# A change to a kernel

A Trainium2 kernel in raw Bass. Each change is traced through the code before it is run; then its result is given, and at the end why.

## The inputs

The reference program's inputs, by name, type and shape:

~~~text
x: float32 [16, 112, 256]
ctx_1024: float32 [16, 375, 256]
mask_BxS2_bf1: bool [16, 375]
mask_1x1xSxS2_ik1: int32 [1, 1, 112, 375]
g_xattn: float32 [4]
g_ffn: float32 [4]
L0_xattn_wq: float32 [256, 256]
L0_xattn_bq: float32 [256]
L0_xattn_wk: float32 [256, 256]
L0_xattn_bk: float32 [256]
L0_xattn_wv: float32 [256, 256]
L0_xattn_bv: float32 [256]
L0_xattn_ln_g: float32 [256]
L0_xattn_ln_b: float32 [256]
L0_xattn_kan_base_w: float32 [256, 256]
L0_xattn_kan_spline_w: float32 [256, 256, 8]
L0_xattn_kan_spline_scaler: float32 [256, 256]
L0_ffn_Wq: float32 [256, 256]
L0_ffn_routers: float32 [255, 256]
L0_ffn_leaf_keys: float32 [256, 256]
L0_ffn_leaf_values: float32 [256, 256]
L0_ffn_Wout_w: float32 [256, 256]
L0_ffn_Wout_b: float32 [256]
L1_xattn_Wq: float32 [1024, 256]
L1_xattn_Wkv: float32 [2048, 256]
L1_xattn_Wout: float32 [256, 1024]
L1_xattn_b_out: float32 [256]
L1_ffn_w1: float32 [8, 256, 128]
L1_ffn_b1: float32 [8, 128]
L1_ffn_w2: float32 [8, 128, 256]
L1_ffn_b2: float32 [8, 256]
L1_ffn_centroids: float32 [8, 256]
L1_ffn_w_route: float32 [8, 256]
L2_xattn_Wq: float32 [256, 256]
L2_xattn_bq: float32 [256]
L2_xattn_Wk: float32 [256, 256]
L2_xattn_bk: float32 [256]
L2_xattn_Wv: float32 [256, 256]
L2_xattn_bv: float32 [256]
L2_xattn_Wo: float32 [256, 256]
L2_xattn_bo: float32 [256]
L2_ffn_ln_w: float32 [256]
L2_ffn_Wg: float32 [256, 8]
L2_ffn_bg: float32 [8]
L2_ffn_W1a: float32 [8, 256, 1024]
L2_ffn_b1a: float32 [8, 1024]
L2_ffn_W1b: float32 [8, 256, 1024]
L2_ffn_b1b: float32 [8, 1024]
L2_ffn_W2: float32 [8, 1024, 256]
L2_ffn_b2: float32 [8, 256]
L3_xattn_Wq: float32 [256, 256]
L3_xattn_bq: float32 [256]
L3_xattn_Wk: float32 [256, 256]
L3_xattn_bk: float32 [256]
L3_xattn_Wv: float32 [256, 256]
L3_xattn_bv: float32 [256]
L3_xattn_Wo: float32 [256, 256]
L3_xattn_bo: float32 [256]
L3_ffn_w1: float32 [8, 704, 256]
L3_ffn_w2: float32 [8, 256, 704]
L3_ffn_w3: float32 [8, 704, 256]
L3_ffn_new_w1: float32 [1, 704, 256]
L3_ffn_new_w2: float32 [1, 256, 704]
L3_ffn_new_w3: float32 [1, 704, 256]
L3_ffn_gate_weight: float32 [8, 256]
L3_ffn_new_gate_weight: float32 [1, 256]
L3_ffn_gate_bias: float32 [1]
~~~

## The kernel

This version passes the check below. Parts that the changes do not touch are left out, as marked.

~~~python
from contextlib import ExitStack
import numpy as np
import concourse.bass as bass
from concourse import mybir
F32 = mybir.dt.float32
U8 = mybir.dt.uint8
I32 = mybir.dt.int32
ALU = mybir.AluOpType
ACT = mybir.ActivationFunctionType
AX = mybir.AxisListType
P = 128
B, S, D, SK = 16, 112, 256, 375
DC = D // P
KC = 3
KT = SK // KC
EPS = 1e-5
FLT_MAX = float(np.finfo(np.float32).max)
class Signal:
    def __init__(self, new, name, per):
        self.sem, self.per = new(name), per
    def at(self, b, k=0):
        return b * self.per + (k + 1)
# ... lines 23 to 38 left out
class Core:
    def __init__(self, nc, dram, stack):
        self.nc, self.dram, self.stack = nc, dram, stack
        sb = lambda n, s: stack.enter_context(nc.sbuf_tensor(n, s, F32))
        self.x_all = sb("x_all", [S, B, D])
        self.row_stats = sb("row_stats", [S, B, 6])
        self.ident = sb("ident", [P, P])
        self.ones = sb("ones", [1, P])
        self.minus_half = sb("minus_half", [S, 1])
        self.gates = sb("gates", [S, 8])
        self.spent, self.current = ExitStack(), ExitStack()
        self.spent_sems, self.current_sems = [], []
        self.requested = []
        self.attention_room = Arena(self, "attention_room", 4 * DC * 1024 + 2 * D + 2 * DC * SK)
        self.net_room = Arena(self, "net_room", DC * 1024 + 8 * D + 8)
        self.route_room = Arena(self, "route_room", 1024)
    def new_signals(self, tag):
        self.spent.close()
        self.spent, self.spent_sems = self.current, self.current_sems
        self.current, self.current_sems = ExitStack(), []
        def new(name):
            sem = self.current.enter_context(self.nc.semaphore(f"{tag}_{name}"))
            self.current_sems.append(sem)
            return sem
        return lambda name, per: Signal(new, name, per)
    def inverse_root(self, pool, t):
        return pool.tensor_tensor(t, t, self.minus_half[:].unsqueeze(1).to_broadcast(list(t.shape)), ALU.pow)
    def lasting(self, name):
        return Signal(lambda n: self.stack.enter_context(self.nc.semaphore(n)), name, 1)
    def request(self, loads, signal):
        self.requested += [(dst, src, signal.sem) for dst, src in loads]
    def load_requested(self, sp):
        for dst, src, sem in self.requested:
# ... lines 72 to 74 left out
        for sem in self.spent_sems:
            pool.sem_clear(sem)
class Arena:
    def __init__(self, core, name, width):
        self.room, self.used = core.stack.enter_context(core.nc.sbuf_tensor(name, [P, width], F32)), 0
# ... lines 80 to 88 stand in the diff
            return part
        return part.rearrange(f"p ({' '.join(letters)}) -> p {' '.join(letters)}", **dict(zip(letters, dims)))
class Norm:
    def __init__(self, core, sb, sig, parts=(B,)):
        self.core = core
        self.mv, self.rstd = sb("mv", [S, B, 2]), sb("rstd", [S, B, 1])
        self.s_mv, self.s_var = sig("ln_mv", 1), sig("ln_var", 1)
        self.ready = sig("rstd_ready", 1).sem
        self.parts = [slice(sum(parts[:k]), sum(parts[:k + 1])) for k in range(len(parts))]
    def on_vector(self, dve):
        for part in self.parts:
            for b in range(part.start, part.stop):
                dve.bn_aggr(self.mv[:, b, :], self.core.row_stats[:, b, :]).then_inc(self.s_mv.sem, 1)
            dve.wait_ge(self.s_mv.sem, part.stop)
            dve.tensor_scalar(self.rstd[:, part], self.mv[:, part, 1:2], EPS, None, ALU.add).then_inc(self.s_var.sem, 1)
    def on_gpsimd(self, pool):
        for k, part in enumerate(self.parts):
            pool.wait_ge(self.s_var.sem, k + 1)
            self.core.inverse_root(pool, self.rstd[:, part]).then_inc(self.ready, 1)
def sub_names(ctx, nc, stage):
    sb = lambda n, s, d=F32: ctx.enter_context(nc.sbuf_tensor(f"{stage}_{n}", s, d))
    ps = lambda n, s, d=F32: ctx.enter_context(nc.psum_tensor(f"{stage}_{n}", s, d))
    return sb, ps
# ... lines 112 to 131 left out
BANKS, TURNS = 3, 3
ROPE_COS, ROPE_SIN, ROPE_SUM, ROPE_STEPS = 0, 1, 2, 3
PARTNERS = [p // 16 * 16 + (p + 8) % 16 for p in range(32)]
LAG = {"k": 1, "v": 1, "xT": 1, "q": 1, "qtok": 1, "rt": 0, "turn": 0, "out": -1,
# ... lines 136 to 141 left out
def attention_stage(core, layer, heads, hd, scale, rope=False, mask=None, kan=False, moe=None):
    nc, dram = core.nc, core.dram
    x_all, ident, gate = core.x_all, core.ident, core.gates[:, layer:layer + 1]
# ... lines 145 to 149 left out
    NG = heads // GH
# ... lines 151 to 180 left out
        sb, ps = sub_names(ctx, nc, tag)
        room = core.attention_room.start()
# ... lines 183 to 212 left out
        s_small, s_w = core.lasting(f"{tag}_small_in"), core.lasting(f"{tag}_weights_in")
        s_ctx = [core.lasting(f"{tag}_ctx_in{i}") for i in range(2)]
        for part, signal in ((small, s_small), (weights, s_w)):
# ... lines 216 to 226 left out
        sig = core.new_signals(tag)
        stats, mv = sb("stats", [S, 6]), sb("mv", [S, 2])
        rstd = sb("rstd", [S, 1])
        xn = sb("xn", [S, D])
        xT = sb("xT", [P, DC, S])
# ... lines 232 to 277 left out
        s_ln = sig("ln_steps", 3)
        s_pow = sig("rstd_ready", 1)
        s_xn = sig("xn_ready", 1)
# ... lines 281 to 283 left out
        s_turned = sig("pT_in_psum", TURNS * NG)
# ... lines 285 to 293 left out
        s_rexp, s_rt, s_rtc = sig("rinv_spread", 1), sig("rinv_turned", 1), sig("rinv_copied", 1)
        s_zero = sig("zeroed", 1)
# ... lines 296 to 932 left out
                    def done(ins, k):
                        ins.then_inc(s_k1.sem, 1)
                        hold(s_k1.sem, s_k1.at(b, k))
# ... lines 936 to 1077 left out
    core.x_rest_in = core.lasting("x_rest_in")
    s_in = core.stack.enter_context(nc.semaphore("x_in"))
# ... lines 1080 to 1101 left out
def tree_stage(core):
    nc, dram, x_all, ident = core.nc, core.dram, core.x_all, core.ident
    gate = core.gates[:, 4:5]
    LEVELS = 8
    M = 2 ** LEVELS
    PAIRS = B // 2
    with ExitStack() as ctx:
        sb, ps = sub_names(ctx, nc, "f0")
        room = core.net_room.start()
        wq, routers = room([P, DC, D]), room([P, DC, M - 1])
        leaves, wout, borow = room([P, DC, M]), room([P, DC, D]), room([S, D])
        loads = [(wq[:], dram["L0f_wq"]), (routers[:], dram["L0f_routersT"]), (leaves[:], dram["L0f_leavesT"]),
                 (wout[:], dram["L0f_woutT"]), (borow[:], dram["L0f_bout"].to_broadcast([S, D]))]
        s_w = core.lasting("f0_weights_in")
        core.request(loads, s_w)
        yield
        sig = core.new_signals("f0")
        norm_x = Norm(core, sb, sig, (2, B - 2))
        route_w, leaf_w = sb("route_w", [P, DC, M - 1]), sb("leaf_w", [P, DC, D])
        xn = sb("xn", [S, 2, 2, D])
        xT, leafT = sb("xT", [P, DC, 2, S]), sb("leafT", [P, 2, DC, 2, S])
# ... lines 1123 to 1125 left out
        x_ps, l_ps = ps("x_ps", [P, DC, 2, P]), ps("l_ps", [P, DC, 2, P])
        r_ps, y_ps = ps("r_ps", [S, 2, D]), ps("y_ps", [S, 2, 2, D])
        s_wps, s_wsb = sig("weights_multiplied", 1), sig("weights_copied", 1)
        s_xn, s_xps, s_xT = sig("xn_ready", 2), sig("x_turned", 1), sig("xT_ready", 1)
# ... lines 1130 to 1133 left out
        with nc.Block() as block:
# ... lines 1135 to 1232 left out
            def _(dve):
# ... lines 1234 to 1240 left out
                def tree(g):
# ... lines 1242 to 1245 left out
                    for level in range(LEVELS):
# ... lines 1247 to 1254 left out
                        else:
                            ins = dve.tensor_tensor(below, paths[level - 1][:].unsqueeze(3)
# ... lines 1257 to 1267 left out
                dve.wait_ge(s_w.sem, 16 * len(loads))
                dve.tensor_scalar(borow[:], borow[:], gate, None, ALU.mult).then_inc(s_bias.sem, 1)
                dve.wait_ge(norm_x.ready, 1)
                normed(0)
                dve.wait_ge(norm_x.ready, 2)
                normed(1)
                for t in range(PAIRS + 4):
                    if 0 <= t - 4 < PAIRS:
                        update(t - 4)
                    if t + 2 < PAIRS:
# ... lines 1278 to 1298 stand in the diff
    name = lambda n: f"L{layer}f_{n}"
    gate = core.gates[:, 4 + layer:5 + layer]
    dense = layer == 1
    RMS_EPS = float(np.finfo(np.float32).eps)
    with ExitStack() as ctx:
        sb, ps = sub_names(ctx, nc, tag)
        room = core.route_room.start()
        wg = room([P, DC, E])
        loads = [(wg[:], dram[name("gateT")])]
# ... lines 1308 to 1310 left out
        else:
            T, LIMITS = Plan.tiles_for(E), -(-B * S // Plan.SLOTS)
            bg = room([1, E])
            number, below = room([S, E]), room([S, S])
            limits, before, tile_no = room([S, LIMITS]), room([S, E * E]), room([1, T])
            slot_no, first_no = room([S, P]), room([S, T])
            token, spare = room([S, B]), room([P, 1])
# ... lines 1318 to 1320 left out
                      (tile_no[:], dram[f"tile_no{E}"]), (slot_no[:], dram["slot_no"].to_broadcast([S, P])),
# ... lines 1322 to 1326 left out
        s_w = core.lasting(f"{tag}_weights_in")
        core.request(loads, s_w)
        yield
        if dense:
            moe.xT_all = xT_all = moe.stack.enter_context(nc.sbuf_tensor("xT_all", [P, DC, B, S], F32))
            moe.mix = mix = moe.stack.enter_context(nc.sbuf_tensor("mix", [S, B, E], F32))
        else:
            moe.plan = plan = Plan(core, moe.stack, layer, E)
        sig = core.new_signals(tag)
# ... lines 1336 to 1342 left out
            share = sb("share", [S, 2, B])
            kept = sb("kept", [S, B, D])
            slot_i, low_i = sb("slot_i", [S, 2 * B], I32), sb("low_i", [S, 2 * B], I32)
            low, high = sb("low", [S, 2 * B]), sb("high", [S, 2 * B])
            in_tile, at_slot = sb("in_tile", [S, 2 * B, 3, T]), sb("at_slot", [S, 2 * B, P])
            unused = sb("unused", [P, T])
            table_ps = ps("table_ps", [P, 512])
            at, place = sb("at", [S, B, 8], mybir.dt.uint32), sb("place", [S, B, 8])
            every_one = sb("every_one", [S, S])
            chosen = sb("chosen", [S, 2, B, E])
            total_a, total_b = sb("total_a", [S, 2 * B, E]), sb("total_b", [S, 2 * B, E])
            over, tiles_of = sb("over", [S, E, LIMITS]), sb("tiles_of", [S, E])
            earlier, first, ends = sb("earlier", [S, E, E]), sb("first", [S, E]), sb("ends", [S, E])
            passed, slot_f = sb("passed", [1, T, E]), sb("slot_f", [S, 2 * B])
            expert_f = sb("expert_f", [1, T])
            count_ps = ps("count_ps", [S, 2, 512])
        norm_x = Norm(core, sb, sig)
        mv, rstd, rms = norm_x.mv, norm_x.rstd, sb("rms", [S, B, 1])
        xn, xT = sb("xn", [S, 2, D]), sb("xT", [P, 2, DC, S])
        logits = sb("logits", [S, B, E])
        best, total = sb("best", [S, B, 8]), sb("total", [S, B])
        x_ps, l_ps = ps("x_ps", [P, 2, 512]), ps("l_ps", [S, 2, 512])
# ... lines 1365 to 1367 left out
        s_xn = sig("xn_ready", 1)
        s_rms, s_rms_root, s_l1 = sig("rms_steps", 1), sig("rms_root", 1), sig("route_part", 1)
        x_copies = DC if layer == 2 else 1
        s_xps, s_xT, s_all = sig("x_turned", 1), sig("xT_ready", x_copies), sig("x_kept", 1)
        s_lps, s_l, s_tick = sig("logits_done", 1), sig("logits_copied", 1), sig("tick", 0)
        s_cos = sig("cosine_part", 1)
        s_rt, s_to_act, s_act = sig("route_steps", 1), sig("for_scalar", 1), sig("scalar_done", 1)
        s_mps, s_m, s_yps, s_y = sig("mix_turned", 1), sig("mixT_ready", 1), sig("bias_done", 1), sig("bias_added", 1)
        s_mix = sig("mix_ready", 1)
        s_chosen, s_count, s_kept = sig("chosen_ready", 1), sig("counts_done", 1), sig("rows_stored", 1)
        s_spots, s_table = sig("spots_ready", 1), sig("table_done", 1)
# ... lines 1379 to 1417 left out
                def score(b, par):
                    pe.wait_ge(s_xT.sem, s_xT.at(b, x_copies - 1))
                    if has(b, 2):
                        pe.wait_ge(s_l.sem, s_l.at(b - 2))
                    for c in range(DC):
                        mm = pe.matmul(l_ps[:, par, 0:E], xT[:, par, c, :], wg[:, c, :], start=(c == 0),
                                       stop=(cosine and c == DC - 1))
                    if cosine:
                        for c in range(DC):
                            mm = pe.matmul(l_ps[:, par, 8:16], xT[:, par, c, :], cnT[:, c, :], start=(c == 0),
                                           stop=(c == DC - 1))
                    else:
                        mm = pe.matmul(l_ps[:, par, 0:E], ones[0:1, 0:S], bg[:], start=False, stop=True)
                    mm.then_inc(s_lps.sem, 1)
# ... lines 1432 to 1531 left out
                def apply(b, par):
                    if dense and has(b, 2):
                        dve.wait_ge(s_xps.sem, s_xps.at(b - 2))
                    dve.tensor_scalar(row_of(b, par), x_all[:, b, :], mv[:, b, 0:1], by[:, b, :],
                                      ALU.subtract, ALU.mult).then_inc(s_xn.sem, 1)
# ... lines 1537 to 1557 left out
                def done(ins):
                    steps[0] += 1
                    ins.then_inc(s_rt.sem, 1)
                    dve.wait_ge(s_rt.sem, steps[0])
# ... lines 1562 to 1661 left out
GB = B // G
GN = GB * S
def small_experts_stage(core, moe):
    nc, dram, x_all = core.nc, core.dram, core.x_all
    E = 8
    with ExitStack() as ctx:
        sb, ps = sub_names(ctx, nc, "e1")
        room = core.net_room.start()
        w1, b1, w2 = room([P, DC, E * P]), room([P, E]), room([P, E, D])
        loads = [(w1, "L1f_w1"), (b1, "L1f_b1"), (w2, "L1f_w2")]
        s_w = core.lasting("e1_weights_in")
# ... lines 1673 to 1675 left out
        sig = core.new_signals("e1")
        hid = sb("hid", [P, 2, GN])
        u_ps = ps("u_ps", [P, 2, 512])
        y_ps = ps("y_ps", [S, 2, GB, D])
# ... lines 1680 to 1682 left out
        with nc.Block() as block:
# ... lines 1684 to 1717 left out
            def _(act):
# ... lines 1719 to 1728 left out
            def _(dve):
                def body(g):
                    for e in range(E):
                        dve.wait_ge(s_down.sem, s_down.at(g, e))
                        for t in range(GB):
                            b = g * GB + t
                            if e > 0:
                                dve.wait_ge(s_y.sem, s_y.at(g, (e - 1) * GB + t))
                            dve.scalar_tensor_tensor(out=x_all[:, b, :], in0=y_ps[:, e % 2, t, :],
                                                     scalar=mix[:, b, e:e + 1], in1=x_all[:, b, :],
# ... lines 1739 to 1761 stand in the diff
        parts = [slice(P - r, P) for r in rows]
        up_loads, down_loads = [(w1, "w1"), (w3, "w3")], [(w2, "w2")]
# ... lines 1764 to 1782 stand in the diff
        s_result = sig("result_stored", 1)
        s_tick = [sig(f"tick{i}", 0) for i in range(2)]
# ... lines 1785 to 1796 left out
        def down_weights_in(eng, t, par):
            eng.wait_ge(s_down_w[par].sem, half(t, par) * (len(down_loads) + biased))
# ... lines 1799 to 1808 stand in the diff
                def add(t):
                    pool.wait_ge(s_y.sem, s_y.at(t))
                    if t >= 1:
# ... lines 1812 to 1819 stand in the diff
                    if t + 2 < T:
                        gather(t + 2)
                    add(t)
# ... lines 1823 to 1830 stand in the diff
                        sp.wait_ge(s_up.sem, s_up.at(t - 2, FC - 1))
                        sp.sem_inc(s_tick[0].sem, 1)
                    for dst, what in up_loads:
                        sp.dma_start(dst[:, par], dram[name(what)][e]).then_inc(s_up_w[par].sem, 16)
                    if has(t, 2):
                        sp.wait_ge(s_y.sem, s_y.at(t - 2))
                        sp.sem_inc(s_tick[0].sem, 1)
                    for dst, what in down_loads:
                        sp.dma_start(dst[:, par], dram[name(what)][e]).then_inc(s_down_w[par].sem, 16)
                    if biased:
                        sp.dma_start(b2[:, par], dram[name("b2")][bass.ds(e, 1), :].to_broadcast([P, D]))\
# ... lines 1842 to 1849 stand in the diff
                    for b in range(B):
                        sp.dma_start(x_all[:, b, :], plan.sums[b * S:(b + 1) * S, :]).then_inc(s_back.sem, 16)
                else:
                    sp.dma_start(out.rearrange("b s d -> (b s) d").rearrange("(p c) d -> p (c d)", p=P),
                                 plan.sums[0:B * S, :].rearrange("(p c) d -> p (c d)", p=P)).then_inc(s_result.sem, 16)
# ... lines 1855 to 1877 stand in the diff
                    down_weights_in(pe, t, par)
                    if has(t, 2):
# ... lines 1880 to 1889 left out
                    down(t, par)
                turn(0, 0)
# ... lines 1892 to 1905 stand in the diff
                    for f in range(FC):
                        r, i = rows[f], (par * FC + f) % RING
                        act.wait_ge(s_up.sem, s_up.at(t, f))
                        if has(t, 1) or f >= RING:
                            act.wait_ge(s_hid.sem, s_hid.at(t, f) - RING)
                        act.activation(silu[parts[f], i, :], ab_ps[0:r, i, 0:SLOTS], ACT.Silu,
                                       bias=b1[0:r, par, f:f + 1] if biased else 0.0).then_inc(s_silu.sem, 1)
                    if next_tile(t):
                        copy_xT(t + 1)
                    if biased:
                        if has(t, 2):
                            act.wait_ge(s_y.sem, s_y.at(t - 2))
# ... lines 1918 to 1930 stand in the diff
                    for f in range(FC):
                        r, i = rows[f], (par * FC + f) % RING
# ... lines 1933 to 1944 left out
                    part = plan.part[:, bass.ds(t, 1)]
# ... lines 1946 to 1949 left out
                            .then_inc(s_y.sem, 1)
                    else:
# ... lines 1952 to 1958 stand in the diff
def flamingo(nc, dram, out):
    with ExitStack() as stack:
        core = Core(nc, dram, stack)
        moe = [None] + [Moe() for _ in range(3)]
        todo = [
            attention_stage(core, 0, heads=8, hd=32, scale=D ** -0.5, kan=True),
            tree_stage(core),
            attention_stage(core, 1, heads=16, hd=64, scale=64 ** -0.5, mask="keys"),
# ... lines 1967 to 1977 stand in the diff
        for i, stage in enumerate(todo):
            if i + 1 < len(todo):
# ... lines 1980 to 1982 left out
def host_layout(inputs):
    get = lambda n: np.asarray(inputs[n])
    def chunks(a):
# ... lines 1986 to 1991 stand in the diff
        "gates": np.concatenate([get("g_xattn"), get("g_ffn")]).reshape(1, 8),
        "ident": np.eye(P, dtype=np.float32),
# ... lines 1994 to 2000 left out
        "spare": (np.arange(P, dtype=np.float32) + B * S + 1).reshape(P, 1),
        "numbers8": np.arange(8, dtype=np.float32).reshape(1, 8),
# ... lines 2003 to 2011 stand in the diff
    o["L0x_bqrow"], o["L0x_bvrow"] = row(get("L0_xattn_bq")), row(get("L0_xattn_bv"))
    o["L0x_ln_g"], o["L0x_ln_b"] = col(get("L0_xattn_ln_g")), col(get("L0_xattn_ln_b"))
# ... lines 2014 to 2028 left out
    for layer in (2, 3):
# ... lines 2030 to 2036 left out
    inv_freq = np.float32(1.0) / np.float32(10000.0) ** (np.arange(0, 16, 2, dtype=np.float32) / np.float32(16))
    freqs = np.arange(SK, dtype=np.float32)[None, :] * inv_freq[np.arange(P) % 8][:, None]
# ... lines 2039 to 2045 stand in the diff
    o["L2f_w2"] = per_expert(get("L2_ffn_W2"))
# ... lines 2047 to 2053 stand in the diff
    o["L3f_w3"] = per_expert(w3[:, :, :5 * P])
    padded = np.zeros((w2.shape[0], 6 * P, D), np.float32)
    padded[:, :5 * P], padded[:, -(P // 2):] = w2[:, :5 * P], w2[:, 5 * P:]
    o["L3f_w2"] = per_expert(padded)
    return {k: np.ascontiguousarray(a) for k, a in o.items()}
def kernel(**inputs):
# ... lines 2060 to 2063 left out
    dram = {k[3:]: nc.dram_tensor(k, a.shape, mybir.dt.from_np(a.dtype), kind="ExternalInput").ap()
# ... lines 2065 to 2069 left out
~~~

## The check

Each version is built for the chip and then run in the instruction-level simulator with its race detector on. The run must end, and the outputs must be finite and agree with the reference within bounds. A version can fail by a data race, a semaphore race, a deadlock, NaN or inf, wrong values, a read of memory that it has not written, or a refusal by the build. The simulator fills memory that was never written with NaN and refuses most reads of bytes that still belong to an earlier tile. The race detector takes semaphore waits and drains, with what follows from them, as order. Queue order serves between TensorE's matmuls and transposes, except in the row-tile case below; on another engine it does not order a compute instruction's write after an earlier compute instruction's read, whatever the distance. It also counts as data races, when nothing orders them, two engines on one PSUM bank and 32-partition quadrant, reads included; two matmuls from different row tiles of one tiling mode into one bank and quadrant; and two Pool instructions in which different Q7 cores both read or both write the same 16 partitions, the cores being counted from each operand's start partition. A wait on an engine's compute instruction covers its earlier compute instructions. Most reads of SBUF or PSUM bytes last written under another tensor's name are refused, padding included.

## Change 1, to the kernel above

~~~diff
--- before.py
+++ after.py
@@ -80,9 +80,14 @@
     def start(self):
         self.used = 0
         return self.take
+    def lend(self):
+        other = Arena.__new__(Arena)
+        other.room, other.used = self.room, 0
+        return other.take
     def take(self, shape):
         rows, *dims = shape
         begin, self.used = self.used, self.used + int(np.prod(dims))
+        assert self.used <= self.room.shape[1]
         part = self.room[0:rows, begin:self.used]
         letters = "abc"[:len(dims)]
         if len(dims) == 1:
@@ -1278,21 +1283,6 @@
                         normed(t + 2)
                     if 0 <= t - 1 < PAIRS:
                         tree(t - 1)
-class Plan:
-    SLOTS = P
-    PAIRS = 2 * B * S
-    @classmethod
-    def tiles_for(cls, E):
-        return (cls.PAIRS + E * (cls.SLOTS - 1)) // cls.SLOTS
-    def __init__(self, core, ctx, layer, E):
-        T = self.tiles = self.tiles_for(E)
-        sb = lambda n, s, d=F32: ctx.enter_context(core.nc.sbuf_tensor(f"p{layer}_{n}", s, d))
-        self.expert = sb("expert", [1, T], I32)
-        self.take, self.put = sb("take", [P, T], mybir.dt.uint32), sb("put", [P, T], mybir.dt.uint32)
-        self.part = sb("part", [P, T])
-        dram = lambda n, rows: core.nc.dram_tensor(f"p{layer}_{n}", (rows, D), F32, kind="Internal").ap()
-        self.rows, self.sums = dram("rows", B * S), dram("sums", B * S + P)
-SPOTS = 8
 def route_stage(core, layer, E, moe):
     nc, dram, x_all, ident, ones = core.nc, core.dram, core.x_all, core.ident, core.ones
     tag = f"r{layer}"
@@ -1739,23 +1729,76 @@
                                                      op0=ALU.mult, op1=ALU.add).then_inc(s_y.sem, 1)
                 groups(dve, body)
     moe.stack.close()
-def experts_stage(core, layer, E, F, moe, out=None):
+class Plan:
+    SLOTS = P
+    PAIRS = 2 * B * S
+    @classmethod
+    def tiles_for(cls, E):
+        return (cls.PAIRS + E * (cls.SLOTS - 1)) // cls.SLOTS
+    def __init__(self, core, sb, layer, E):
+        T = self.tiles = self.tiles_for(E)
+        self.expert = sb("expert", [1, T], I32)
+        self.take, self.put = sb("take", [P, T], mybir.dt.uint32), sb("put", [P, T], mybir.dt.uint32)
+        self.part = sb("part", [P, T])
+        dram = lambda n, rows: core.nc.dram_tensor(f"p{layer}_{n}", (rows, D), F32, kind="Internal").ap()
+        self.rows, self.sums = dram("rows", B * S), dram("sums", B * S + P)
+PAIRS = B // 2
+QUADRANT = 32
+SPOTS = 8
+SHARES = 64
+def moe_stage(core, layer, E, F, moe, out=None):
     nc, dram, x_all, ident = core.nc, core.dram, core.x_all, core.ident
     name = lambda n: f"L{layer}f_{n}"
-    yield
-    plan = moe.plan
+    gate = core.gates[:, 4 + layer:5 + layer]
+    RMS_EPS = float(np.finfo(np.float32).eps)
+    C = 2 * B
+    T, SLOTS, LIMITS = Plan.tiles_for(E), Plan.SLOTS, -(-B * S // Plan.SLOTS)
     FC = -(-F // P)
     rows = [min(P, F - f * P) for f in range(FC)]
-    T, SLOTS = plan.tiles, plan.SLOTS
     biased = layer == 2
     RING = 4
     assert 2 * FC % RING == 0
+    room = core.route_room.start()
+    wg, bg = room([P, DC, QUADRANT]), room([S, E])
+    number, below = room([S, E]), room([S, S])
+    limits, tile_no = room([S, LIMITS]), room([1, T])
+    slot_no, first_no = room([S, P]), room([S, T])
+    token, spare = room([S, B]), room([P, 1])
+    loads = [(wg[:], dram[name("gateT")]), (bg[:], dram[name("gate_bias")].to_broadcast([S, E])),
+             (number[:], dram[f"numbers{E}"].to_broadcast([S, E])),
+             (below[:], dram["below"]), (limits[:], dram["limits"].to_broadcast([S, LIMITS])),
+             (tile_no[:], dram[f"tile_no{E}"]), (slot_no[:], dram["slot_no"].to_broadcast([S, P])),
+             (first_no[:], dram[f"first_no{E}"].to_broadcast([S, T])),
+             (token[:], dram["token"]), (spare[:], dram["spare"])]
+    if biased:
+        ln_w = room([P, DC])
+        loads.append((ln_w[:], dram[name("ln_w")]))
+    s_w = core.lasting(f"m{layer}_weights_in")
+    core.request(loads, s_w)
+    yield
     if out is None:
-        s_back = core.lasting(f"e{layer}_x_back")
+        s_back = core.lasting(f"m{layer}_x_back")
         moe.x_in = s_back.sem
     with ExitStack() as ctx:
-        sb, ps = sub_names(ctx, nc, f"e{layer}")
-        sig = core.new_signals(f"e{layer}")
+        sb, ps = sub_names(ctx, nc, f"m{layer}")
+        sig = core.new_signals(f"m{layer}")
+        plan = Plan(core, sb, layer, E)
+        lent = core.attention_room.lend()
+        in_tile, spots = lent([S, C, SHARES + T]), lent([S, C, T])
+        xT = lent([P, PAIRS, DC, 2 * S])
+        at_slot = core.net_room.lend()([S, C, P])
+        kept = sb("kept", [S, B, D])
+        logitsT, logits = sb("logitsT", [P, 2, 2 * S]), sb("logits", [S, B, E])
+        best, share, total = sb("best", [S, B, 8]), sb("share", [S, 2, B]), sb("total", [S, B])
+        at, place = sb("at", [S, B, 8], mybir.dt.uint32), sb("place", [S, B, 2])
+        every_one, again = sb("every_one", [S, S]), sb("again", [S, E, C])
+        chosen, order = sb("chosen", [S, E, C]), sb("order", [S, E, C])
+        over, tiles_of = sb("over", [S, E, LIMITS]), sb("tiles_of", [S, E])
+        first, ends = sb("first", [S, E]), sb("ends", [S, E])
+        passed, expert_f = sb("passed", [1, T, E]), sb("expert_f", [1, T])
+        slot_f, slot_i, low_i = sb("slot_f", [S, C]), sb("slot_i", [S, C], I32), sb("low_i", [S, C], I32)
+        low, high = sb("low", [S, C]), sb("high", [S, C])
+        table, unused = sb("table", [SHARES + T, P]), sb("unused", [P, T])
         half_f = F % P == P // 2
         F1, F3 = (F + P // 2, F - P // 2) if half_f else (F, F)
         w1, w3, w2 = sb("w1", [P, 2, DC, F1]), sb("w3", [P, 2, DC, F3]), sb("w2", [P, 2, FC, D])
@@ -1764,19 +1807,33 @@
         if biased:
             b1, b3, b2 = sb("b1", [P, 2, FC]), sb("b3", [P, 2, FC]), sb("b2", [P, 2, D])
             b2_part = sb("b2_part", [P, 2, D])
-            ln_w = sb("ln_w", [P, DC])
             down_loads += [(b1, "b1"), (b3, "b3")]
         x_in = sb("x_in", [P, 2, D])
-        xT = sb("xT", [P, DC, SLOTS])
+        x_inT = sb("x_inT", [P, DC, SLOTS])
         silu = sb("silu", [P, RING, SLOTS])
         hid = sb("hid", [P, FC, SLOTS])
         y_out = sb("y_out", [P, 2, D])
-        x_ps, ab_ps, y_ps = ps("x_ps", [P, DC, SLOTS]), ps("ab_ps", [P, RING, 512]), ps("y_ps", [P, 2, 512])
+        banks = ps("banks", [P, 8, 512])
+        x_ps, lT_ps, l_ps = banks[:, 0:4], banks[:, 4:6], banks[0:S, 6:8]
+        count_ps, table_ps, idle_ps = banks[0:S, 4], banks[0:SHARES + T, 5], banks[0:S, 7]
+        rows_ps, shares_ps = banks[:, 6, 0:T], banks[:, 4, 0:T]
+        ab_ps, y_ps, in_ps = banks[:, 0:4], banks[:, 4:6], banks[:, 7]
+        norm_x = Norm(core, sb, sig, (2, 6, 8))
+        mv, rstd = norm_x.mv, norm_x.rstd
+        s_zero = sig("zeroed", 1)
+        s_xn, s_xps, s_xT = sig("xn_ready", 1), sig("x_turned", 1), sig("xT_ready", 1)
+        s_gate = sig("gate_scaled", 1)
+        s_lT, s_lTc, s_l = sig("logitsT_done", 1), sig("logitsT_copied", 1), sig("logits_done", 1)
+        s_rt, s_to_act, s_act = sig("route_steps", 1), sig("for_scalar", 1), sig("scalar_done", 1)
+        s_order, s_count, s_kept = sig("order_ready", 1), sig("counts_done", 1), sig("rows_stored", 1)
+        s_expert = sig("experts_listed", 1)
+        s_in_tile, s_shares, s_spots = sig("in_tile_ready", 1), sig("shares_ready", 1), sig("spots_ready", 1)
+        s_table, s_tablec, s_turned = sig("table_done", 1), sig("table_copied", 1), sig("table_turned", 1)
+        s_take, s_plan = sig("rows_to_take", 1), sig("plan_ready", 1)
         s_up_w = [sig(f"up_weights_in{i}", 1) for i in range(2)]
         s_down_w = [sig(f"down_weights_in{i}", 1) for i in range(2)]
-        s_ln = sig("ln_w_in", 1)
         s_x = [sig(f"x_in{i}", 1) for i in range(2)]
-        s_xps, s_xT = sig("x_turned", 1), sig("xT_ready", DC if biased else 1)
+        s_inps, s_inT = sig("rows_turned", 1), sig("rowsT_ready", DC if biased else 1)
         s_up, s_silu, s_hid = sig("up_done", FC), sig("silu_done", FC), sig("hid_ready", FC)
         s_down, s_y, s_b2 = sig("down_done", 1), sig("y_copied", 1), sig("b2_scaled", 1)
         s_begun, s_put = sig("sums_begun", 1), sig("rows_added", 16)
@@ -1799,10 +1856,18 @@
         with nc.Block() as block:
             @block.gpsimd
             def _(pool):
+                norm_x.on_gpsimd(pool)
+                pool.memset(in_tile[:, :, T:SHARES], 0.0).then_inc(s_zero.sem, 1)
                 core.clear_spent(pool)
+                for p in range(C // SPOTS):
+                    c = slice(p * SPOTS, (p + 1) * SPOTS)
+                    pool.wait_ge(s_in_tile.sem, p + 1)
+                    pool.tensor_tensor(in_tile[:, c, SHARES:], spots[:, c],
+                                       share[:].rearrange("s k b -> s (k b)")[:, c].unsqueeze(2)
+                                       .to_broadcast([S, SPOTS, T]), ALU.mult).then_inc(s_shares.sem, 1)
                 def gather(t):
                     if t >= 2:
-                        pool.wait_ge(s_xps.sem, s_xps.at(t - 2))
+                        pool.wait_ge(s_inps.sem, s_inps.at(t - 2))
                     pool.indirect_dma_start(x_in[:, t % 2, :], None, plan.rows,
                                             bass.IndirectOffsetOnAxis(plan.take[:, t:t + 1], 0))\
                         .then_inc(s_x[t % 2].sem, 16)
@@ -1812,8 +1877,11 @@
                         pool.wait_ge(s_put.sem, 16 * t)
                     else:
                         pool.wait_ge(s_begun.sem, 16)
+                        pool.wait_ge(s_plan.sem, 2)
                     pool.indirect_dma_start(plan.sums, bass.IndirectOffsetOnAxis(plan.put[:, t:t + 1], 0),
                                             y_out[:, t % 2, :], None, compute_op=ALU.add).then_inc(s_put.sem, 16)
+                pool.wait_ge(s_kept.sem, 16 * PAIRS)
+                pool.wait_ge(s_take.sem, 1)
                 gather(0)
                 gather(1)
                 for t in range(T):
@@ -1823,8 +1891,10 @@
                 pool.wait_ge(s_put.sem, 16 * T)
             @block.sync
             def _(sp):
-                if biased:
-                    sp.dma_start(ln_w[:], dram[name("ln_w")]).then_inc(s_ln.sem, 16)
+                for p in range(PAIRS):
+                    sp.wait_ge(s_xn.sem, 2 * p + 2)
+                    sp.dma_start(plan.rows[2 * p * S:2 * (p + 1) * S, :].rearrange("(b s) d -> s b d", s=S),
+                                 kept[:, 2 * p:2 * p + 2, :]).then_inc(s_kept.sem, 16)
                 def load(t, par):
                     e = sp.value_load(plan.expert[0:1, bass.ds(t, 1)], min_val=0, max_val=E - 1)
                     if has(t, 2):
@@ -1842,8 +1912,9 @@
                             .then_inc(s_down_w[par].sem, 16)
                 def body(t, par):
                     load(t, par)
-                    if isinstance(t, int) and t == 1:
+                    if isinstance(t, int) and t == 2 * ((T - 1) // 2):
                         core.load_requested(sp)
+                sp.wait_ge(s_expert.sem, 1)
                 each_tile(sp, body)
                 sp.wait_ge(s_put.sem, 16 * T)
                 if out is None:
@@ -1855,23 +1926,79 @@
                     sp.wait_ge(s_result.sem, 16)
             @block.tensor
             def _(pe):
+                def idle(count):
+                    for _ in range(count):
+                        pe.matmul(idle_ps, ident[0:S, 0:S], x_all[:, 0:2, :].rearrange("s b d -> s (b d)"),
+                                  start=True, stop=True)
+                def turn_pair(p):
+                    pe.wait_ge(s_xn.sem, 2 * p + 2)
+                    if p >= 4:
+                        pe.wait_ge(s_xT.sem, p - 3)
+                    for c in range(DC):
+                        for i in range(2):
+                            mm = pe.transpose(x_ps[:, p % 4, (2 * c + i) * S:(2 * c + i + 1) * S],
+                                              kept[:, 2 * p + i, c * P:(c + 1) * P], ident[0:S, 0:S])
+                    mm.then_inc(s_xps.sem, 1)
+                def score(h):
+                    pe.wait_ge(s_xT.sem, 4 * h + 4)
+                    for c in range(DC):
+                        for g in range(4):
+                            mm = pe.matmul(lT_ps[QUADRANT * g:QUADRANT * (g + 1), h, 0:2 * S], wg[:, c, :],
+                                           xT[:, 4 * h + g, c, :], start=(c == 0), stop=(c == DC - 1))
+                    mm.then_inc(s_lT.sem, 1)
+                def turn_score(h):
+                    pe.wait_ge(s_lTc.sem, h + 1)
+                    for i in range(2):
+                        mm = pe.transpose(l_ps[:, h, i * P:(i + 1) * P], logitsT[:, h, i * S:(i + 1) * S], ident[:])
+                    mm.then_inc(s_l.sem, 1)
+                pe.wait_ge(s_w.sem, 16 * len(loads))
+                if biased:
+                    pe.wait_ge(s_gate.sem, DC)
+                for p in range(4):
+                    turn_pair(p)
+                turn_pair(4)
+                score(0)
+                turn_pair(5)
+                turn_score(0)
+                turn_pair(6)
+                turn_pair(7)
+                score(1)
+                turn_score(1)
+                pe.wait_ge(s_order.sem, 1)
+                pe.wait_ge(s_zero.sem, 1)
+                for i, w in enumerate((below, every_one)):
+                    mm = pe.matmul(count_ps[:, i * E:(i + 1) * E], w[:], order[:, :, C - 1], start=True, stop=True)
+                mm.then_inc(s_count.sem, 1)
+                idle(6)
+                for c in range(C):
+                    if c % SPOTS == 0:
+                        pe.wait_ge(s_shares.sem, c // SPOTS + 1)
+                        pe.wait_ge(s_spots.sem, c // SPOTS + 1)
+                    mm = pe.matmul(table_ps[:, 0:P], in_tile[:, c, :], at_slot[:, c, :],
+                                   start=(c == 0), stop=(c == C - 1))
+                mm.then_inc(s_table.sem, 1)
+                pe.wait_ge(s_tablec.sem, 1)
+                for begin, turned in ((0, rows_ps), (SHARES, shares_ps)):
+                    mm = pe.transpose(turned, table[begin:begin + T, :], ident[begin:begin + T, begin:begin + T])
+                mm.then_inc(s_turned.sem, 1)
+                idle(4)
                 def turn(t, par):
                     pe.wait_ge(s_x[par].sem, half(t, par))
                     if has(t, 1):
-                        pe.wait_ge(s_xT.sem, s_xT.at(t, 0) - 1)
+                        pe.wait_ge(s_inT.sem, s_inT.at(t, 0) - 1)
                     for c in range(DC):
-                        mm = pe.transpose(x_ps[:, c, :], x_in[:, par, c * P:(c + 1) * P], ident[:, :])
-                    mm.then_inc(s_xps.sem, 1)
+                        mm = pe.transpose(in_ps[:, c * SLOTS:(c + 1) * SLOTS], x_in[:, par, c * P:(c + 1) * P], ident[:, :])
+                    mm.then_inc(s_inps.sem, 1)
                 def up(t, par):
                     up_weights_in(pe, t, par)
-                    pe.wait_ge(s_xT.sem, s_xT.at(t + 1) - 1)
+                    pe.wait_ge(s_inT.sem, s_inT.at(t + 1) - 1)
                     for f in range(FC):
                         if has(t, 1) or f >= RING:
                             pe.wait_ge(s_hid.sem, s_hid.at(t, f) - RING)
                         for i, w in enumerate((w1,) if rows[f] < P else (w1, w3)):
                             for c in range(DC):
                                 mm = pe.matmul(ab_ps[:, (par * FC + f) % RING, i * SLOTS:(i + 1) * SLOTS],
-                                               w[:, par, c, f * P:(f + 1) * P], xT[:, c, :],
+                                               w[:, par, c, f * P:(f + 1) * P], x_inT[:, c, :],
                                                start=(c == 0), stop=(c == DC - 1))
                         mm.then_inc(s_up.sem, 1)
                 def down(t, par):
@@ -1892,14 +2019,42 @@
                 each_tile(pe, body)
             @block.scalar
             def _(act):
+                act.dma_start(plan.sums[0:B * S, :].rearrange("(b s) d -> s b d", s=S), x_all[:]).then_inc(s_begun.sem, 16)
+                def copy_pair(p):
+                    act.wait_ge(s_xps.sem, p + 1)
+                    act.activation(xT[:, p], x_ps[:, p % 4, 0:2 * DC * S].rearrange("p (c s) -> p c s", c=DC),
+                                   ACT.Copy).then_inc(s_xT.sem, 1)
+                def copy_score(h):
+                    act.wait_ge(s_lT.sem, h + 1)
+                    act.activation(logitsT[:, h], lT_ps[:, h, 0:2 * S], ACT.Copy).then_inc(s_lTc.sem, 1)
+                def squash(h):
+                    act.wait_ge(s_to_act.sem, h + 1)
+                    act.activation(logits[:, 8 * h:8 * h + 8], logits[:, 8 * h:8 * h + 8], ACT.Sigmoid).then_inc(s_act.sem, 1)
+                for p in range(5):
+                    copy_pair(p)
+                copy_score(0)
+                copy_pair(5)
+                copy_pair(6)
+                copy_pair(7)
+                if layer == 3:
+                    squash(0)
+                copy_score(1)
+                if layer == 3:
+                    squash(1)
+                else:
+                    act.wait_ge(s_to_act.sem, 1)
+                    act.activation(share[:, 1, :], share[:, 1, :], ACT.Exp).then_inc(s_act.sem, 1)
+                act.wait_ge(s_turned.sem, 1)
+                act.activation(plan.part[:], shares_ps, ACT.Copy).then_inc(s_plan.sem, 1)
                 def copy_xT(t):
-                    act.wait_ge(s_xps.sem, s_xps.at(t))
+                    act.wait_ge(s_inps.sem, s_inps.at(t))
                     if biased:
                         for c in range(DC):
-                            act.activation(xT[:, c, :], x_ps[:, c, :], ACT.Copy, scale=ln_w[:, c:c + 1])\
-                                .then_inc(s_xT.sem, 1)
+                            act.activation(x_inT[:, c, :], in_ps[:, c * SLOTS:(c + 1) * SLOTS], ACT.Copy,
+                                           scale=ln_w[:, c:c + 1]).then_inc(s_inT.sem, 1)
                     else:
-                        act.activation(xT[:], x_ps[:], ACT.Copy).then_inc(s_xT.sem, 1)
+                        act.activation(x_inT[:], in_ps[:, 0:DC * SLOTS].rearrange("p (c s) -> p c s", c=DC), ACT.Copy)\
+                            .then_inc(s_inT.sem, 1)
                 def body(t, par):
                     if biased:
                         down_weights_in(act, t, par)
@@ -1918,13 +2073,131 @@
                             act.sem_inc(s_tick[1].sem, 1)
                         act.activation(b2_part[:, par, :], b2[:, par, :], ACT.Copy, scale=plan.part[:, bass.ds(t, 1)])\
                             .then_inc(s_b2.sem, 1)
-                act.dma_start(plan.sums[0:B * S, :].rearrange("(b s) d -> s b d", s=S), x_all[:]).then_inc(s_begun.sem, 16)
                 if biased:
-                    act.wait_ge(s_ln.sem, 16)
+                    act.wait_ge(s_w.sem, 16 * len(loads))
                 copy_xT(0)
+                act.wait_ge(s_plan.sem, 2)
                 each_tile(act, body)
             @block.vector
             def _(dve):
+                steps = [0]
+                def done(ins):
+                    steps[0] += 1
+                    ins.then_inc(s_rt.sem, 1)
+                    dve.wait_ge(s_rt.sem, steps[0])
+                for k, part in enumerate(norm_x.parts):
+                    for b in range(part.start, part.stop):
+                        dve.bn_aggr(mv[:, b, :], core.row_stats[:, b, :]).then_inc(norm_x.s_mv.sem, 1)
+                    dve.wait_ge(norm_x.s_mv.sem, part.stop)
+                    if biased:
+                        dve.tensor_scalar(rstd[:, part], mv[:, part, 1:2], 1.0 + RMS_EPS, EPS * RMS_EPS, ALU.mult, ALU.add)\
+                            .then_inc(norm_x.s_var.sem, 1)
+                    else:
+                        dve.tensor_scalar(rstd[:, part], mv[:, part, 1:2], EPS, None, ALU.add).then_inc(norm_x.s_var.sem, 1)
+                dve.memset(every_one[:], 1.0)
+                done(dve.memset(again[:], 1.0))
+                done(dve.memset(again[:, :, 0:1], 0.0))
+                dve.wait_ge(s_w.sem, 16 * len(loads))
+                if biased:
+                    for c in range(DC):
+                        dve.tensor_scalar(wg[:, c, :], wg[:, c, :], ln_w[:, c:c + 1], None, ALU.mult).then_inc(s_gate.sem, 1)
+                def apply(k):
+                    dve.wait_ge(norm_x.ready, k + 1)
+                    part = norm_x.parts[k]
+                    for b in range(part.start, part.stop):
+                        dve.tensor_scalar(kept[:, b, :], x_all[:, b, :], mv[:, b, 0:1], rstd[:, b, :],
+                                          ALU.subtract, ALU.mult).then_inc(s_xn.sem, 1)
+                def take_logits(h):
+                    dve.wait_ge(s_l.sem, h + 1)
+                    done(dve.tensor_tensor(logits[:, 8 * h:8 * h + 8].rearrange("s (g i) e -> s i g e", i=2),
+                                           l_ps[:, h, 0:2 * P].rearrange("s (i g e) -> s i g e", i=2, g=4)[:, :, :, 0:E],
+                                           bg[:].unsqueeze(1).unsqueeze(1).to_broadcast([S, 2, 4, E]), ALU.add))
+                    if layer == 3:
+                        dve.sem_inc(s_to_act.sem, 1)
+                def find_best(h):
+                    if layer == 3:
+                        dve.wait_ge(s_act.sem, h + 1)
+                    for b in range(8 * h, 8 * h + 8):
+                        last = dve.max(best[:, b, :], logits[:, b, :])
+                    done(last)
+                    for b in range(8 * h, 8 * h + 8):
+                        last = dve.max_index(at[:, b, :], best[:, b, :], logits[:, b, :])
+                    done(last)
+                def choose(h):
+                    done(dve.tensor_copy(place[:, 8 * h:8 * h + 8], at[:, 8 * h:8 * h + 8, 0:2]))
+                    done(dve.tensor_tensor(
+                        chosen[:].rearrange("s e (k b) -> s k b e", k=2)[:, :, 8 * h:8 * h + 8],
+                        number[:].unsqueeze(1).unsqueeze(1).to_broadcast([S, 2, 8, E]),
+                        place[:, 8 * h:8 * h + 8].rearrange("s b k -> s k b").unsqueeze(3).to_broadcast([S, 2, 8, E]),
+                        ALU.is_equal))
+                apply(0)
+                apply(1)
+                apply(2)
+                take_logits(0)
+                find_best(0)
+                choose(0)
+                take_logits(1)
+                find_best(1)
+                choose(1)
+                flat = lambda t: t[:].rearrange("s e c -> s (e c)")
+                done(dve.tensor_tensor_scan(flat(order), flat(again), flat(chosen), 0.0, ALU.mult, ALU.add))
+                dve.sem_inc(s_order.sem, 1)
+                if layer == 2:
+                    done(dve.tensor_tensor(share[:, 1, :], best[:, :, 1], best[:, :, 0], ALU.subtract))
+                    dve.sem_inc(s_to_act.sem, 1)
+                else:
+                    done(dve.tensor_tensor(total[:], best[:, :, 0], best[:, :, 1], ALU.add))
+                    done(dve.tensor_scalar(total[:], total[:], 1e-20, None, ALU.add))
+                dve.wait_ge(s_count.sem, 1)
+                earlier, in_all = count_ps[:, 0:E], count_ps[:, E:2 * E]
+                done(dve.tensor_tensor(over[:], in_all.unsqueeze(2).to_broadcast([S, E, LIMITS]),
+                                       limits[:].unsqueeze(1).to_broadcast([S, E, LIMITS]), ALU.is_gt))
+                done(dve.tensor_reduce(tiles_of[:], over[:], AX.X, ALU.add))
+                done(dve.tensor_tensor_scan(ends[:], every_one[:, 0:E], tiles_of[:], 0.0, ALU.mult, ALU.add))
+                done(dve.tensor_tensor(first[:], ends[:], tiles_of[:], ALU.subtract))
+                done(dve.scalar_tensor_tensor(out=first[:], in0=first[:], scalar=float(SLOTS), in1=earlier,
+                                              op0=ALU.mult, op1=ALU.add))
+                done(dve.tensor_tensor(order[:], order[:], first[:].unsqueeze(2).to_broadcast([S, E, C]), ALU.add))
+                done(dve.tensor_tensor(order[:], order[:], chosen[:], ALU.mult))
+                done(dve.tensor_reduce(slot_f[:], order[:].rearrange("s e c -> s c e"), AX.X, ALU.add))
+                done(dve.tensor_scalar(slot_i[:], slot_f[:], -1.0, None, ALU.add))
+                done(dve.tensor_scalar(low_i[:], slot_i[:], P - 1, None, ALU.bitwise_and))
+                done(dve.tensor_copy(low[:], low_i[:]))
+                done(dve.tensor_tensor(high[:], slot_f[:], low[:], ALU.subtract))
+                done(dve.tensor_tensor(passed[:], tile_no[:].unsqueeze(2).to_broadcast([1, T, E]),
+                                       ends[0:1].unsqueeze(1).to_broadcast([1, T, E]), ALU.is_ge))
+                done(dve.tensor_reduce(expert_f[:], passed[:], AX.X, ALU.add))
+                done(dve.tensor_scalar(plan.expert[:], expert_f[:], float(E - 1), None, ALU.min))
+                dve.sem_inc(s_expert.sem, 1)
+                if layer == 2:
+                    dve.wait_ge(s_act.sem, 1)
+                    done(dve.tensor_scalar(total[:], share[:, 1, :], 1.0, None, ALU.add))
+                    done(dve.reciprocal(share[:, 0, :], total[:]))
+                    done(dve.tensor_tensor(share[:, 1, :], share[:, 1, :], share[:, 0, :], ALU.mult))
+                else:
+                    done(dve.reciprocal(total[:], total[:]))
+                    done(dve.tensor_tensor(share[:], best[:, :, 0:2].rearrange("s b k -> s k b"),
+                                           total[:].unsqueeze(1).to_broadcast([S, 2, B]), ALU.mult))
+                done(dve.tensor_scalar(share[:], share[:], gate, None, ALU.mult))
+                for p in range(C // SPOTS):
+                    c = slice(p * SPOTS, (p + 1) * SPOTS)
+                    b = slice(p * SPOTS % B, p * SPOTS % B + SPOTS)
+                    done(dve.tensor_tensor(spots[:, c], first_no[:].unsqueeze(1).to_broadcast([S, SPOTS, T]),
+                                           high[:, c].unsqueeze(2).to_broadcast([S, SPOTS, T]), ALU.is_equal))
+                    dve.sem_inc(s_in_tile.sem, 1)
+                    dve.tensor_tensor(in_tile[:, c, 0:T], spots[:, c],
+                                      token[:, b].unsqueeze(2).to_broadcast([S, SPOTS, T]), ALU.mult)
+                    dve.tensor_tensor(at_slot[:, c], slot_no[:].unsqueeze(1).to_broadcast([S, SPOTS, P]),
+                                      low[:, c].unsqueeze(2).to_broadcast([S, SPOTS, P]), ALU.is_equal)\
+                        .then_inc(s_spots.sem, 1)
+                dve.wait_ge(s_table.sem, 1)
+                dve.tensor_copy(table[:], table_ps[:, 0:P]).then_inc(s_tablec.sem, 1)
+                dve.wait_ge(s_turned.sem, 1)
+                dve.tensor_scalar(plan.take[:], rows_ps, 1.0, 0.0, ALU.subtract, ALU.max).then_inc(s_take.sem, 1)
+                done(dve.tensor_scalar(unused[:], rows_ps, 0.0, spare[:, 0:1], ALU.is_equal, ALU.mult))
+                dve.scalar_tensor_tensor(out=plan.put[:], in0=rows_ps, scalar=-1.0, in1=unused[:],
+                                         op0=ALU.add, op1=ALU.add).then_inc(s_plan.sem, 1)
+                dve.wait_ge(s_plan.sem, 2)
                 def body(t, par):
                     if biased:
                         down_weights_in(dve, t, par)
@@ -1952,7 +2225,6 @@
                         dve.tensor_scalar(y_out[:, par, :], y_ps[:, par, 0:D], part, None, ALU.mult)\
                             .then_inc(s_y.sem, 1)
                 each_tile(dve, body)
-    moe.stack.close()
 class Moe:
     def __init__(self):
         self.stack = ExitStack()
@@ -1967,11 +2239,9 @@
             route_stage(core, 1, 8, moe[1]),
             small_experts_stage(core, moe[1]),
             attention_stage(core, 2, heads=16, hd=16, scale=0.25, rope=True),
-            route_stage(core, 2, 8, moe[2]),
-            experts_stage(core, 2, 8, 1024, moe[2]),
+            moe_stage(core, 2, 8, 1024, moe[2]),
             attention_stage(core, 3, heads=16, hd=16, scale=0.25, mask="scores", moe=moe[2]),
-            route_stage(core, 3, 9, moe[3]),
-            experts_stage(core, 3, 9, 704, moe[3], out=out),
+            moe_stage(core, 3, 9, 704, moe[3], out=out),
         ]
         next(todo[0])
         setup_stage(core)
@@ -1986,6 +2256,7 @@
         return np.ascontiguousarray(a.reshape(a.shape[0] // P, P, *a.shape[1:]).swapaxes(0, 1))
     turned = lambda a: chunks(np.ascontiguousarray(a.T))
     row = lambda a: np.ascontiguousarray(a.reshape(1, -1))
+    wide = lambda a: np.pad(a, ((0, 0), (0, 0), (0, QUADRANT - a.shape[2])))
     col = lambda a: np.ascontiguousarray(a.reshape(-1, P).T)
     o = {
         "x": get("x"),
@@ -2003,9 +2274,8 @@
         "numbers9": np.arange(9, dtype=np.float32).reshape(1, 9),
     }
     for e in (8, 9):
-        o[f"before{e}"] = np.tril(np.ones((e, e), np.float32), -1).reshape(1, -1)
         o[f"tile_no{e}"] = np.arange(Plan.tiles_for(e), dtype=np.float32).reshape(1, -1)
-        o[f"first_no{e}"] = o[f"tile_no{e}"] * Plan.SLOTS
+        o[f"first_no{e}"] = o[f"tile_no{e}"] * Plan.SLOTS + 1
     for n in "qkv":
         o[f"L0x_w{n}T"] = turned(get(f"L0_xattn_w{n}"))
         o[f"L0x_b{n}"] = col(get(f"L0_xattn_b{n}"))
@@ -2039,7 +2309,7 @@
     sign = np.where(np.arange(P) % 16 < 8, -1.0, 1.0).astype(np.float32)
     o["L2x_cos"] = np.cos(freqs)
     o["L2x_sin"] = np.sin(freqs) * sign[:, None]
-    o["L2f_gateT"], o["L2f_gate_bias"] = chunks(get("L2_ffn_Wg")), row(get("L2_ffn_bg"))
+    o["L2f_gateT"], o["L2f_gate_bias"] = wide(chunks(get("L2_ffn_Wg"))), row(get("L2_ffn_bg"))
     o["L2f_ln_w"], o["L2f_b2"] = col(get("L2_ffn_ln_w")), get("L2_ffn_b2")
     per_expert = lambda a: np.ascontiguousarray(a.reshape(a.shape[0], a.shape[1] // P, P, a.shape[2]).transpose(0, 2, 1, 3))
     o["L2f_w1"], o["L2f_w3"] = per_expert(get("L2_ffn_W1a")), per_expert(get("L2_ffn_W1b"))
@@ -2047,7 +2317,7 @@
     for n, what in (("b1", "b1a"), ("b3", "b1b")):
         o[f"L2f_{n}"] = np.ascontiguousarray(get(f"L2_ffn_{what}").reshape(8, 8, P).transpose(0, 2, 1))
     both = lambda a, b: np.concatenate([get(a), get(b)], axis=0)
-    o["L3f_gateT"] = turned(both("L3_ffn_gate_weight", "L3_ffn_new_gate_weight"))
+    o["L3f_gateT"] = wide(turned(both("L3_ffn_gate_weight", "L3_ffn_new_gate_weight")))
     o["L3f_gate_bias"] = row(np.concatenate([np.zeros(8, np.float32), get("L3_ffn_gate_bias")]))
     w1, w3, w2 = (both(f"L3_ffn_{n}", f"L3_ffn_new_{n}").transpose(0, 2, 1) for n in ("w1", "w3", "w2"))
     o["L3f_w1"] = per_expert(np.concatenate([w1, w3[:, :, 5 * P:]], axis=2))
~~~

### Trace

1. Hunks in order.
 - `Arena`: `lend()` gives a second cursor over the same room; `take` asserts the width.
 - `Plan` and `SPOTS = 8` move below and `Plan` takes `sb`; new constants are `PAIRS = B // 2`, `QUADRANT = 32`, `SHARES = 64`.
 - `route_stage` plus `experts_stage` become `moe_stage` for layers 2 and 3; constants go to route_room, `in_tile`, `spots`, `xT` to attention_room, `at_slot` to net_room.
 - PSUM is one tensor `banks` of 8 banks with aliased views; many new semaphores.
 - Pool: norm, zeros, shares product, later gather. SP: `kept` stores, `s_expert`, later `load_requested`. PE, ACT and DVE: routing before the tile loop.
 - Host: `wide` gate weights, `first_no + 1`, `before` removed.

2. Sizes. PAIRS is 3584, so T = 4600//128 = 35 for E=8 and 4727//128 = 36 for E=9. With T=36 the attention room needs 32·100 + 32·36 + 8·2·224 = 3200+1152+3584 = 7936 of 8192+512+1500 = 10204. `at_slot` needs 4096 of 4104. Route room needs at most 64+9+9+112+14+36+128+36+16+1+2 = 427 of 1024. The small-experts loads are 2048+8+2048 = 4104, exactly the net room. Added SBUF is chiefly `kept` (16 KiB); three weight buffers are 48 KiB, rooms about 60 KiB, `x_all` 16 KiB; far from 208 KiB. `SHARES+T` is 100 partitions, legal.

3. Does `load_requested` overwrite lent bytes? In layer 2 it fires at t = 2·(34//2) = 34, the last tile. Before it SP has passed `sp.wait_ge(s_up.sem, s_up.at(t - 2, FC - 1))`, and PE raises that only after the table matmuls, which waited `s_shares`, `s_spots` and `s_zero`. All uses of `in_tile`, `spots`, `at_slot`, `xT` precede it. Whether `each_tile` passes 34 as an int is in omitted lines; nothing printed contradicts it. Layer 3 has no next stage to load.

4. Norm and transposes. DVE gives `s_var` 1, 2, 3; Pool waits those in order; `apply(k)` waits `ready` k+1. `s_xn` reaches 16 and SP and PE wait 2p+2, up to 16. The layer-2 scale is (v+EPS)·RMS_EPS + v = v(1+R)+R·EPS, as written. `turn_pair(p)` uses bank p%4; for p=4 it waits `s_xT` ≥ 1, for p=7 ≥ 4, so the ACT read of that bank is done. 4·112 = 448 columns fit one bank.

5. Can PE and ACT block each other? PE: pairs 0–4, `score(0)` (s_xT ≥ 4), pair 5, `turn_score(0)` (s_lTc ≥ 1). ACT: copies 0–4, `copy_score(0)`. PE's `score(1)` needs s_xT 8; ACT copies 5–7 with no wait but `s_xps`. In layer 3 `squash(0)` needs `s_to_act` 1, given by `take_logits(0)` after `s_l` 1, already possible. Then `copy_score(1)`, `turn_score(1)`, `take_logits(1)`, `squash(1)`. In layer 2 ACT waits for the Exp input after the order scan. No cycle.

6. Column tiles in `score`: outputs at partitions 0, 32, 64, 96 of bank 4+h, with M=32 and K=128. Could `start=(c == 0)` for g=1 wipe g=0? The Trainium skill's PSUM page makes the zero region bank × written quadrants, so each g clears only its own. All 128 partitions of `logitsT` are thus written. Pair p = 4h+g and half i give b = 8h+2g+i, matching `"s (g i) e -> s i g e"`; the padded columns are dropped by `0:E`.

7. Bank reuse.
 - Bank 4: ACT's `copy_score(0)`, then counts after `s_order`, then `shares_ps` after `s_tablec`, reached by DVE only after all count reads; `y_ps` after DVE passes `s_plan` ≥ 2, which includes ACT's read.
 - Bank 5: `copy_score(1)`, table, DVE copy, then `y_ps`.
 - Bank 6: `l_ps[:, 0]`, later `rows_ps`.
 - Bank 7: `l_ps[:, 1]` is read before `s_order`, and `idle(6)` comes after that wait; `in_ps` follows both idles on PE.
 - Banks 0–3: `score(1)` waited s_xT 8, so `ab_ps` is free.
 While idle writes bank 7, DVE reads bank 4 or 6 and ACT bank 4.

8. The two table transposes start at rows 0 and 64. Different row tiles of one tiling mode into one bank and quadrant, with nothing ordering them, would be a race. Their outputs are `banks[:, 6, 0:T]` and `banks[:, 4, 0:T]`, separate banks. `ident[64:64+T, 64:64+T]` shares the operand's start partition. The one increment is on the second; a wait on it covers the earlier, as the check says.

9. Counting. `again` is 1 with column 0 zero, so the scan restarts at each expert; `order[:, :, C-1]` is the total. `order` is changed only after `s_count`, so PE's read is over. `first` becomes 128·(start tile)+earlier; adding the inclusive count gives a one-based slot. `low` is (slot−1)&127 and `high = slot_f - low` is 128·tile+1, which is what the changed `first_no` holds. At p=0 c=0..7, b=0..7; p=2 c=16..23, b=0..7; p=3 c=24..31, b=8..15: consistent with c = k·16+b.

10. Table inputs. Columns 0:T come from DVE, T:64 from Pool's memset, 64:100 from Pool's product; every byte PE reads is written. Pool waits `s_in_tile` p+1, raised after `done` on `spots`, with `share` finished earlier. The `in_tile` product carries no increment, but `s_spots` sits on the next DVE instruction and covers it. Pool operands all start at partition 0, so cores keep their partitions; none lies in PSUM.

11. Plan outputs. `take` is max(token−1, 0), nonnegative for uint32. An empty slot gives `put` = −1+spare = 1792+p, inside the 1920 rows of sums. Is `s_plan` ambiguous, with ACT and DVE both adding 1? Every wait is for 2, so both are needed. Pool gathers after `s_kept` 128 (all eight stores) and `s_take`; scatters after `s_begun` 16 and `s_plan` 2. ACT's `copy_xT(0)` needs only PE's turn, which needs the gather, so its later `s_plan` wait closes no loop.

12. Weights and `x_all`. SP reads `plan.expert` after `s_expert`, raised after `done`. `ln_w` now arrives with `s_w`; ACT, DVE and PE wait it, PE also `s_gate` 2. The write-back to `x_all` waits `s_put` 16·T, which follows `s_begun` and, through `s_y` and PE, both idles.

13. Removed parts. `moe.stack.close()` went with the tensors that moved to the stage's `ctx`. `Plan(core, moe.stack, ...)` stays in `route_stage`, but under `else` of `dense`, and layer 1 never takes it. `clear_spent` is still called, only later in the block. `before{e}` has no remaining reader on a taken path.

14. Weighing: no fault emerged. The riskiest access is the overlay of `in_tile`, `spots` and `xT` on the attention room, closed by SP's `s_up.at(32, FC - 1)` wait before loading at t=34; next are the aliased PSUM views, closed by `s_order` and `s_plan`. What stays open is the omitted `each_tile` and any PSUM tensor held for the whole kernel, since all 8 banks are taken. The forecast is a pass.

Verdict before the run: it passes the check (chance of passing: 76 in 100).

### Result

The version passed the check. It also gave the right result on a Trainium2 chip.

## Why change 1 passed

A near version failed with a data race:

~~~text
PsumBankConflict: PSUM bank conflict (core 0): PE WRITE(m2_banks) and the earlier PE WRITE(m2_banks) both use PSUM bank 6, partitions 0-31, and nothing orders them: the earlier instruction is PE instruction #6857 and engine PE is only synchronized with PE instructions through #6856. PSUM collision: two Tensor Engine matmuls from different row tiles (stationary operands at SBUF partitions 0 and 64, tiling mode 64x128) write the same PSUM bank quadrant (partitions 0-127 and 0-127) without ordering. The PE array runs different row tiles of one tiling mode concurrently; on trn2 this is NRT error 1004 (PSUM_COLLISION) at 4 or more fp32 columns per matmul and silently wrong sums at 1-2 columns.
[cut]
~~~

From that version to this one:

~~~diff
--- before.py
+++ after.py
@@ -1816,5 +1816,6 @@
         banks = ps("banks", [P, 8, 512])
         x_ps, lT_ps, l_ps = banks[:, 0:4], banks[:, 4:6], banks[0:S, 6:8]
-        count_ps, table_ps, slots_ps, idle_ps = banks[0:S, 4], banks[0:SHARES + T, 5], banks[:, 6], banks[0:S, 7]
+        count_ps, table_ps, idle_ps = banks[0:S, 4], banks[0:SHARES + T, 5], banks[0:S, 7]
+        rows_ps, shares_ps = banks[:, 6, 0:T], banks[:, 4, 0:T]
         ab_ps, y_ps, in_ps = banks[:, 0:4], banks[:, 4:6], banks[:, 7]
         norm_x = Norm(core, sb, sig, (2, 6, 8))
@@ -1978,7 +1979,6 @@
                 mm.then_inc(s_table.sem, 1)
                 pe.wait_ge(s_tablec.sem, 1)
-                for i, begin in enumerate((0, SHARES)):
-                    mm = pe.transpose(slots_ps[:, i * P:i * P + T], table[begin:begin + T, :],
-                                      ident[begin:begin + T, begin:begin + T])
+                for begin, turned in ((0, rows_ps), (SHARES, shares_ps)):
+                    mm = pe.transpose(turned, table[begin:begin + T, :], ident[begin:begin + T, begin:begin + T])
                 mm.then_inc(s_turned.sem, 1)
                 idle(4)
@@ -2046,5 +2046,5 @@
                     act.activation(share[:, 1, :], share[:, 1, :], ACT.Exp).then_inc(s_act.sem, 1)
                 act.wait_ge(s_turned.sem, 1)
-                act.activation(plan.part[:], slots_ps[:, P:P + T], ACT.Copy).then_inc(s_plan.sem, 1)
+                act.activation(plan.part[:], shares_ps, ACT.Copy).then_inc(s_plan.sem, 1)
                 def copy_xT(t):
                     act.wait_ge(s_inps.sem, s_inps.at(t))
@@ -2194,5 +2194,4 @@
                 dve.tensor_copy(table[:], table_ps[:, 0:P]).then_inc(s_tablec.sem, 1)
                 dve.wait_ge(s_turned.sem, 1)
-                rows_ps = slots_ps[:, 0:T]
                 dve.tensor_scalar(plan.take[:], rows_ps, 1.0, 0.0, ALU.subtract, ALU.max).then_inc(s_take.sem, 1)
                 done(dve.tensor_scalar(unused[:], rows_ps, 0.0, spare[:, 0:1], ALU.is_equal, ALU.mult))
~~~

The place that could most easily have broken is the pair of table transposes: `pe.transpose(turned, table[begin:begin + T, :], ...)` for `begin` 0 and `SHARES` = 64. Their stationary operands start at SBUF partitions 0 and 64, so they sit in different row tiles, which the PE array runs concurrently. Queue order does not serve across row tiles of one tiling mode that write one bank and quadrant.

The line that keeps it right is `rows_ps, shares_ps = banks[:, 6, 0:T], banks[:, 4, 0:T]`: the two outputs lie in different banks.

In the near version both went to `slots_ps = banks[:, 6]`, at columns `i * P`. Its message names this: two PE writes to bank 6, row tiles at partitions 0 and 64, the earlier write being PE instruction #6857 while PE is synchronized with its own instructions only through #6856. Disjoint columns did not help, since the collision is by bank and quadrant.

Moving the second output to bank 4 is safe because the earlier user, `count_ps`, is read by DVE before it reaches `s_tablec`, which PE awaits. The later user, `y_ps`, is written only after Pool's `gather(0)`, whose `s_take` wait follows `s_turned`; ACT's read of bank 4 is ordered ahead through its own later `copy_xT(0)`, which PE's `up` awaits.

The rule comes from the message and the check; the Trainium skill's PSUM page states it too.

The trace in hindsight. The forecast was right. Step 8 decided it: it asked whether two row tiles share a bank and closed on the separate banks.

Step 2's 427 for the route room holds as an upper bound, though the sum mixes both layers: `[1, T]` and `[S, T]` are 36 only for E=9, where `ln_w` is absent. The exact needs are 425 for layer 3 and 423 for layer 2, both under 1024.

Step 7's "`y_ps` after DVE passes `s_plan` ≥ 2" holds too: PE's first `up` waits `s_hid` once `f >= RING`, and DVE's tile loop, where the hidden rows are made (the lines that raise `s_hid` are left out), starts only after `dve.wait_ge(s_plan.sem, 2)`. ACT's `copy_xT(0)`, which PE's `up` awaits, is a second order for the same read.

Step 3 rested on the omitted `each_tile`, and step 14 on unseen PSUM tensors; the pass settles both doubts for this check.

When PE transposes or matmuls take stationary operands that start at different partitions in one tiling mode, check that their outputs lie in different PSUM banks or quadrants or are ordered by a wait or an explicit drain; disjoint columns of one bank and quadrant are not enough.
